# A change to a kernel

A Trainium2 kernel in raw Bass. Each change is traced through the code before it is run; then its result is given, and at the end why.

## The inputs

From the reference program:

~~~python
kernel_name = 'mk_pixart_resid_d2_seqx_r4_68aa6a'
~~~

The reference program's inputs, by name, type and shape:

~~~text
x: float32 [16, 256, 256]
cond_1024: float32 [16, 256]
ctx_1024: float32 [16, 256, 256]
L0_xcond_W: float32 [256, 256]
L0_xcond_U: float32 [256, 256]
L0_ffn_Win: float32 [256, 64]
L0_ffn_bin_: float32 [64]
L0_ffn_W1: float32 [64, 16]
L0_ffn_b1: float32 [64, 16]
L0_ffn_W2: float32 [64, 16]
L0_ffn_b2: float32 [64]
L0_ffn_Wout: float32 [64, 256]
L0_ffn_bout: float32 [256]
L1_xcond_attn1_wq: float32 [256, 1024]
L1_xcond_attn1_wk: float32 [256, 1024]
L1_xcond_attn1_wv: float32 [256, 1024]
L1_xcond_attn1_wo: float32 [1024, 256]
L1_xcond_attn1_bo: float32 [256]
L1_xcond_attn2_wq: float32 [256, 1024]
L1_xcond_attn2_wk: float32 [256, 1024]
L1_xcond_attn2_wv: float32 [256, 1024]
L1_xcond_attn2_wo: float32 [1024, 256]
L1_xcond_attn2_bo: float32 [256]
L1_xcond_ff_w1: float32 [256, 2048]
L1_xcond_ff_b1: float32 [2048]
L1_xcond_ff_w2: float32 [1024, 256]
L1_xcond_ff_b2: float32 [256]
L1_xcond_norm1_w: float32 [256, 512]
L1_xcond_norm1_b: float32 [512]
L1_xcond_norm2_w: float32 [256, 512]
L1_xcond_norm2_b: float32 [512]
L1_xcond_norm3_w: float32 [256, 512]
L1_xcond_norm3_b: float32 [512]
L1_ffn_router_w: float32 [8, 256]
L1_ffn_wg: float32 [8, 256, 1024]
L1_ffn_wu: float32 [8, 256, 1024]
L1_ffn_wd: float32 [8, 1024, 256]
~~~

## The kernel

This version passes the check below. Parts that the changes do not touch are left out, as marked.

~~~python
from contextlib import ExitStack, contextmanager
import concourse.bass as bass
from concourse import mybir
ALU = mybir.AluOpType
ACT = mybir.ActivationFunctionType
AX = mybir.AxisListType
F32 = mybir.dt.float32
F32R = mybir.dt.float32r
U32 = mybir.dt.uint32
BF16 = mybir.dt.bfloat16
P = 128
class Tally:
# ... lines 13 to 15 left out
    def next(self, more=1):
        self.n += more
        return self.base + self.n
# ... lines 19 to 21 left out
def repeat(eng, times, tallies, per):
    before = [(t, t.base, t.n) for t in tallies]
    with eng.Fori(0, times) as i:
# ... lines 25 to 28 left out
        for t, base, n in before:
            assert t.n == per.get(t, 0), (t.n, per.get(t, 0), tallies.index(t))
    for t, base, n in before:
        t.base, t.n = base, n + times * per.get(t, 0)
def build(nc, x_in, cond_in, ctx_in, L0W, L0U, Win, bin_, W1, b1, W2, b2, Wout, bout,
          wq1, wk1, wv1, wo1, bo1, wq2, wk2, wv2, wo2, bo2, ffw1, ffb1, ffw2, ffb2,
          n1w, n1b, n2w, n2b, n3w, n3b, router_w, wg, wu, wd, out):
    B, S, D = x_in.shape
    DK = D // P
    BT = S // P
    GB = 2
# ... lines 40 to 50 left out
    E = router_w.shape[0]
    NFE = wg.shape[2] // P
    CAP = int(1.25 * B * S / E)
    ET = CAP // P
    EH = CAP // 2
    SLOTS = E * CAP
    BLOCKS = SLOTS // P
    EPS = 1e-5
    assert GS == 512 and 2 * M == P and CAP % P == 0 and EH <= 512 and E % 2 == 0
    fac2_dram = nc.dram_tensor("cond_rows", [2, B, D], F32).ap()
    ROW = D + E
# ... lines 62 to 66 left out
    with ExitStack() as ctx:
# ... lines 68 to 71 left out
        bank = [ctx.enter_context(nc.psum_tensor(f"bank{i}", [P, 512], F32)) for i in range(8)]
# ... lines 73 to 83 left out
        ident = sb("ident", [P, P])
# ... lines 85 to 113 left out
        def carve(tensor, sizes):
            at, views = 0, []
            for n in sizes:
                views.append(tensor[:, at:at + n])
                at += n
            assert at <= tensor.shape[1], at
# ... lines 120 to 133 left out
        def as_f32(ap):
            return ap.bitcast(F32)
# ... lines 136 to 187 left out
        raw_hi = sem("raw_hi")
# ... lines 189 to 201 left out
        raw = [t[:, :, :].rearrange("p t d -> p (t d)") for t in (xg, z, hat, ctx_nat)]
# ... lines 203 to 208 left out
        def raw_sources(i):
            if i < 2 * HP:
                a, cols = i // HP, slice(i % HP * P, (i % HP + 1) * P)
# ... lines 212 to 214 left out
        pieces = []
        for a, (wv, wo) in enumerate(((wv1, wo1), (wv2, wo2))):
            pieces += [(wv[k * P:(k + 1) * P, :], wv_p[a][0][:, k, :], wv_p[a][1][:, k, :]) for k in range(DK)]
            pieces += [(wo[j * 512:(j + 1) * 512, :].rearrange("(h p) n -> p h n", p=P),
                        wo_p[a][0][:, j * 1024:(j + 1) * 1024], wo_p[a][1][:, j * 1024:(j + 1) * 1024]) for j in range(2)]
        pieces += [(ffw2[j * 512:(j + 1) * 512, :].rearrange("(h p) n -> p h n", p=P),
# ... lines 221 to 228 left out
        def small_loads(eng):
            for n, v in enumerate((bout, bo1, bo2, ffb2)):
# ... lines 231 to 234 left out
            for half in range(2):
                rows = slice(half * M, (half + 1) * M)
# ... lines 237 to 250 left out
        def turned_ctx(act, g, k):
            act.wait_ge(ctx_turned, DK * g + k + 1)
            act.activation(ctxT[:, k, :], bank[6][:, :], ACT.Copy).then_inc(ctx_saved, 1)
        def turn_tiles(pe, src, k, b):
            for t in range(GT):
                last = pe.transpose(bank[b][:, t * P:(t + 1) * P], src[:, t, k * P:(k + 1) * P], ident[:, :])
# ... lines 257 to 263 left out
        def front_sp(sp):
# ... lines 265 to 272 left out
            sp.dma_start(fac2_dram.rearrange("w b d -> b w d"), as_f32(row_parts)).then_inc(rows_moved, 16)
            sp.wait_ge(rows_moved, 16)
            sp.dma_start(as_f32(fac_rows), fac2_dram.rearrange("w b d -> w (b d)")).then_inc(rows_moved, 16)
            def load_raw(i):
                dst = raw_tile[i % RT].rearrange("p (w k n) -> p w k n", w=2, k=DK)
                for w, cols in enumerate(raw_sources(IN_FRONT[i])):
                    sp.dma_start(dst[:, w], cols).then_inc(rawt_loaded[i % RT], 16)
            def store_cut(i):
                sp.wait_ge(tile_cut, i + 1)
                sp.dma_start(cut_tiles[IN_FRONT[i]], as_f32(cut_flat[i % CR])).then_inc(tile_stored[i % CR], 16)
                if i + RT < len(IN_FRONT):
                    load_raw(i + RT)
            def load_piece(j):
                src = pieces[j][0]
                dst = staged[j] if len(src.shape) == 2 else staged[j].rearrange("p (h n) -> p h n", h=4)
                sp.dma_start(dst, src).then_inc(raw_in[j % 4], 16)
# ... lines 289 to 300 left out
            for g in range(G):
# ... lines 302 to 311 left out
                else:
                    for _ in range(8):
                        next(small, None)
                for i in cuts_of[g]:
                    store_cut(i)
            assert next(small, None) is None
# ... lines 318 to 323 left out
            for n, w in enumerate((n1w, n2w, n3w)):
# ... lines 325 to 327 left out
            for j in range(EARLY + 3, len(pieces)):
                sp.wait_ge(raw_lo, j - 2)
                load_piece(j)
        def lo_of(pool, lo, rough, hi, done):
            n = lo.shape[1]
            for o in range(0, n, 256):
                last = pool.tensor_tensor(lo[:, o:o + 256], rough[:, o:o + 256], as_f32(hi[:, o:o + 256]), ALU.subtract)
            last.then_inc(done, 1)
        def front_pool(pool):
            pool.memset(ident[:, :], 0.0).then_inc(const_set, 1)
# ... lines 338 to 341 left out
            pool.affine_select(out=ident[:, :], in_=ident[:, :], compare_op=ALU.not_equal, fill=1.0, base=0,
# ... lines 343 to 352 left out
            for g in range(G):
                if g + 2 < G:
                    power(g + 2)
                for i in cuts_of[g]:
                    pool.wait_ge(cut_hi, i + 1)
                    hi, lo = cut_parts(i)
                    lo_of(pool, lo, raw_tile[i % RT], hi, tile_cut)
                if 2 <= g < EARLY + 2:
                    j = g - 2
                    pool.wait_ge(raw_hi, j + 1)
                    lo_of(pool, pieces[j][2], staged[j], pieces[j][1], raw_lo)
        def front_act(act):
            def turned(g):
                act.wait_ge(tr_done, 2 * (g + 1))
                act.activation(nT[:, 1, :], bank[1][:, :], ACT.Copy).then_inc(hT_saved, 1)
            def tile_hi(i):
# ... lines 369 to 371 left out
                act.activation(cut_parts(i)[0], raw_tile[i % RT], ACT.Copy).then_inc(cut_hi, 1)
            def piece_hi(j):
# ... lines 374 to 377 left out
                act.activation(pieces[j][1], staged[j], ACT.Copy).then_inc(raw_hi, 1)
# ... lines 379 to 383 left out
            for g in range(G):
# ... lines 385 to 393 left out
                for b in range(GB):
                    act.wait_ge(s_done, GB * g + b + 1)
                    act.activation(attn[:, (GT * g + b * DK) * D:(GT * g + (b + 1) * DK) * D], bank[4 + b][:, :],
                                   ACT.Copy).then_inc(s_saved, 1)
# ... lines 398 to 407 left out
        def front_pe(pe):
            pe.wait_ge(const_set, 6)
            pe.wait_ge(lead_loaded, 16 * 3)
            for k in range(DK):
                pe.transpose(bank[0][:, k * B:(k + 1) * B], cond_nat[:, k * P:(k + 1) * P], ident[0:B, 0:B])
            for k in range(DK):
                last = pe.transpose(bank[0][:, 64 + k * E:64 + (k + 1) * E], router_nat[:, k * P:(k + 1) * P],
                                    ident[0:E, 0:E])
# ... lines 416 to 421 left out
            def turn(g):
                pe.wait_ge(hat_ready, GT * (g + 1))
                for k in range(DK):
                    for t in range(GT):
                        last = pe.transpose(bank[k][:, t * P:(t + 1) * P], hat[:, t, k * P:(k + 1) * P], ident[:, :])
                    last.then_inc(tr_done, 1)
            def sums(k):
                for c in range(PAIRS):
                    pe.wait_ge(exps_ready, PAIRS * k + c + 1)
                    for b in range(2):
                        last = pe.matmul(bank[2 + k][:, 0:D], ident[:, :], attn_pair(k, c)[:, b, :], start=(c == 0 and b == 0),
                                         stop=(c == PAIRS - 1 and b == 1))
                last.then_inc(sum_done, 1)
            def biases(g):
                for b in range(GB):
                    at = (GB * g + b) * D
                    last = pe.matmul(bank[2 + b][:, :].rearrange("p (t n) -> p t n", t=BT), ones_p,
                                     fac_rows[:, at:at + D].unsqueeze(1).to_broadcast([2, BT, D]), start=(g > 0),
# ... lines 440 to 472 left out
            pe.transpose(bank[7][:, 0:BIASES], bias_rows, ident[0:BIASES, 0:BIASES]).then_inc(emb_done, 1)
# ... lines 474 to 490 left out
        def piece_lo(dve, j):
            dve.wait_ge(raw_hi, j + 1)
            dve.tensor_tensor(pieces[j][2], staged[j], as_f32(pieces[j][1]), ALU.subtract).then_inc(raw_lo, 1)
# ... lines 494 to 501 left out
        def front_dve(dve):
# ... lines 503 to 510 left out
            def apply(g):
                dve.wait_ge(rstd_ready, g + 1)
                for t in range(GT):
                    dve.tensor_scalar(hat[:, t, :], xbuf[g % 2][:, t, :], aggr[:, t, 0:1], rstd[:, t:t + 1], ALU.subtract,
# ... lines 515 to 534 left out
            dve.tensor_tensor(row_parts[:, 1, :], bank[7][0:B, 0:D], as_f32(row_parts[:, 0, :]), ALU.subtract).then_inc(rows_hi, 1)
# ... lines 536 to 548 left out
            for k in range(DK):
                for c in range(PAIRS):
                    dve.tensor_tensor(attn_pair(k, c), attn_pair(k, c), col_k[k].unsqueeze(1).to_broadcast([P, 2, D]),
                                      ALU.subtract).then_inc(shifted, 1)
# ... lines 553 to 562 left out
            for i in LATE:
                dve.wait_ge(cut_hi, i + 1)
                hi, lo = cut_parts(i)
                dve.tensor_tensor(lo, raw_tile[i % RT], as_f32(hi), ALU.subtract).then_inc(tile_cut, 1)
# ... lines 567 to 636 left out
        RINGS = 4
# ... lines 638 to 671 left out
        act_routed = sem("act_routed")
        found = sem("found")
        iota_set = sem("iota_set")
        pre_done = sem("pre_done")
        place_ready = sem("place_ready")
        inverted = sem("inverted")
        w_stored = sem("w_stored")
        slots_ready = sem("slots_ready")
        expert_cut = carve(parts, [2 * DK * NFE * P] * 2 + [NFE * D] * 2 + [DK * CAP] * 2 + [NFE * CAP] * 2)
# ... lines 681 to 688 stand in the diff
        xg2 = flat(xgs[1])
        expert_i = xg2[:, 0:NT * E].bitcast(INT).rearrange("p (t e) -> p t e", t=NT)
        token_i = xg2[:, 256:256 + NT].bitcast(INT)
        token_f = xg2[:, 288:288 + NT]
        top_p, top_w = (xg2[:, 320 + 64 * i:384 + 64 * i].rearrange("p (c t) -> p c t", c=2) for i in two)
        by_token = xg2[:, 448:448 + 4 * NT].rearrange("p (c t) -> p c t", c=4)
        thr, part, room = (xg2[:, 576 + E * i:576 + E * (i + 1)] for i in range(3))
        thr_q, flag_q, passed, *_ = (xg2[:, 600 + i:601 + i] for i in range(8))
        trial, chosen, counted_here, base, *held = (xg2[:, 4 * i:4 * i + 4] for i in range(6))
# ... lines 698 to 704 left out
        SPARE_T = (CAP + P) // P
# ... lines 706 to 728 left out
        assert P % E == 0 and NT * E % P == 0
# ... lines 730 to 744 left out
        LEAPS = (32, 8, 2)
        QUARTERINGS = 11
        COUNTS = len(LEAPS) + 1 + QUARTERINGS + 1
# ... lines 748 to 753 left out
        def routing_constants(dve):
# ... lines 755 to 761 left out
            dve.tensor_scalar(tile_b, token_f, token_f[:, 0:1], 1.0 / P, ALU.subtract, ALU.mult)
            dve.tensor_scalar(next_p, token_f[:, 0:1], 1.0, None, ALU.add)
            dve.tensor_tensor(less, upper[:, :], ones[:, :], ALU.subtract)
            dve.memset(first_t, 1.0).then_inc(consts_set, 1)
            dve.tensor_reduce(pick, ident[:, :].rearrange("p (a b) -> p b a", b=E), AX.X, ALU.add).then_inc(consts_set, 1)
# ... lines 767 to 769 left out
            for i, leap in enumerate(LEAPS[1:] + (1,)):
# ... lines 771 to 779 left out
        with nc.Block() as block:
            @block.sync
            def _(sp):
                def load_tile(n):
# ... lines 784 to 794 left out
                    if n in FRESH:
                        dst = fresh_raw(n).rearrange("p (w k n) -> p w k n", w=2, k=DK)
                        if n == FRESH[0]:
                            sp.wait_ge(raw_lo, len(pieces))
# ... lines 799 to 802 left out
                        for w, cols in enumerate(raw_sources(i)):
                            sp.dma_start(dst[:, w], cols).then_inc(rawt_loaded[fresh_at(n) % RT], 16)
                    else:
                        sp.dma_start(as_f32(tile_flat[n % NR]), cut_tiles[i]).then_inc(tile_loaded[n % NR], 16)
                def tile_of(r):
                    return (r // (2 * HP)) * HP + r % HP if r < SL else 2 * HP + (r - SL) % NF
                def store_fresh(n):
                    p = fresh_at(n)
                    sp.wait_ge(tile_cut, p + 1)
                    sp.dma_start(cut_tiles[tile_of(n)], as_f32(tile_flat[n % NR])).then_inc(tile_stored[p % CR], 16)
# ... lines 813 to 850 left out
            def _(pool):
                mine = []
                var, ve, xe = (Tally(mine) for _ in range(3))
                def power(r):
                    pool.wait_ge(varB_ready, var.next())
                    pool.tensor_scalar(veps[:, r], aggr[:, r, 1], EPS, None, ALU.add).then_inc(veps_ready, 1)
                    pool.wait_ge(veps_ready, ve.next())
                    pool.tensor_tensor(rstd[:, r], veps[:, r], minus_half[:, r], ALU.pow).then_inc(rstdB_ready, 1)
                every = slice(0, GT)
                def lane_slice(l):
                    return slice(BT * l, BT * (l + 1))
                def add_bias(dst, src, n):
                    tiles = dst.shape[1]
                    return pool.tensor_tensor(dst, src, bias_bc[:, n, :].unsqueeze(1).to_broadcast([P, tiles, D]), ALU.add)
                def ctx_lo(g):
                    for k in range(DK):
                        pool.wait_ge(ctx_hi, DK * g + k + 1)
                        pool.tensor_tensor(ctx_p[1][:, k, :], ctxT[:, k, :], as_f32(ctx_p[0][:, k, :]),
                                           ALU.subtract).then_inc(ctx_cut, 1)
# ... lines 870 to 875 left out
                def x2_power():
                    for l in two:
                        r, n = lane_slice(l), slice(GT + BT * l, GT + BT * (l + 1))
                        pool.wait_ge(varB_ready, var.next())
                        pool.tensor_scalar(x2_var[:, n], x2_aggr[:, r, 1], 1.0 + EPS, EPS * EPS, ALU.mult,
                                           ALU.add).then_inc(x2_veps_ready, 1)
                        pool.wait_ge(x2_veps_ready, xe.next())
                        pool.tensor_tensor(x2_rstd[:, n], x2_var[:, n], minus_half[:, 0:BT], ALU.pow).then_inc(x2_scaled, 1)
                def x2_apply(g):
                    pool.tensor_scalar(x2_var[:, 0:GT], x2_aggr[:, :, 1], EPS, None, ALU.add).then_inc(x2_veps_ready, 1)
                    pool.wait_ge(x2_veps_ready, xe.next())
                    pool.tensor_tensor(x2_rstd[:, 0:GT], x2_var[:, 0:GT], minus_half[:, :], ALU.pow).then_inc(x2_veps_ready, 1)
                    pool.wait_ge(x2_veps_ready, xe.next())
                    for t in range(GT):
                        last = pool.tensor_scalar(hat[:, t, :], xgs[g % 2][:, t, :], x2_aggr[:, t, 0:1], x2_rstd[:, t:t + 1],
                                                  ALU.subtract, ALU.mult)
                    last.then_inc(hat_started, 1)
                def fresh_lo(n):
                    p, (hi, lo) = fresh_at(n), fresh_parts(n)
                    pool.wait_ge(tile_cut, p)
                    pool.wait_ge(cut_hi, p + 1)
                    lo_of(pool, lo, fresh_raw(n), hi, tile_cut)
# ... lines 898 to 933 left out
                pool.wait_ge(raw_lo, len(pieces))
# ... lines 935 to 939 left out
            def _(act):
                def hi_ctx(g):
                    for k in range(DK):
                        act.wait_ge(ctx_saved, DK * g + k + 1)
                        act.activation(ctx_p[0][:, k, :], ctxT[:, k, :], ACT.Copy).then_inc(ctx_hi, 1)
                def turned_x1(g, l):
                    act.wait_ge(x1_turned, 2 * g + l + 1)
                    act.activation(nTB[:, :, l * S:(l + 1) * S], bank[7][:, :].rearrange("p (k n) -> p k n", k=DK),
                                   ACT.Copy).then_inc(x1T_saved, 1)
                def turned_x3(g, k, b):
                    act.wait_ge(x3_turned, DK * g + k + 1)
                    act.activation(nT3[:, k, :], bank[b][:, :], ACT.Copy).then_inc(x3T_saved, 1)
# ... lines 952 to 968 left out
                def gated_hi_of(g, u):
                    act.wait_ge(gated_sum, UNITS * g + u + 1)
                    act.activation(gated_p[u % RINGS][0], bank[up_bank(u)][:, 0:S], ACT.Copy).then_inc(gated_hi, 1)
# ... lines 972 to 974 left out
                def lane_hi(n, l, b):
                    act.wait_ge(modulated, n)
                    act.activation(h_p[0][:, :, l * S:(l + 1) * S], bank[b][:, :].rearrange("p (k n) -> p k n", k=DK),
                                   ACT.Copy).then_inc(h_hi_ready, 1)
                def save_qk(g, s):
                    N, b = SL * g + s, qk_bank(s)
                    act.wait_ge(qk_done, N + 1)
                    act.activation(qk_p[N % 2][0][:, 0:S], b[:, 0:S], ACT.Copy, scale=SCALE)
                    act.activation(qk_p[N % 2][0][:, S:2 * S], b[:, S:2 * S], ACT.Copy).then_inc(qk_hi, 1)
                def exps(g, s, u):
                    N = SL * g + s
# ... lines 986 to 990 left out
                def save_pT(g, s, u):
                    act.wait_ge(pT_done, 2 * (SL * g + s) + u + 1)
                    act.activation(pT[u][:, :, :], bank[2 + u][:, :].rearrange("p (k q) -> p k q", k=BT),
                                   ACT.Copy).then_inc(pT_saved, 1)
                def save_v(g, s):
                    act.wait_ge(v_done, (SL - 1) * g + s + 2)
                    act.activation(v_at[(s // 2 + 1) % 2][:, s % 2, :], bank[5][:, 0:2 * P], ACT.Copy).then_inc(v_ready, 1)
                def o_hi(g, s):
                    act.wait_ge(o_done, SL * g + s + 1)
                    act.activation(o_p[0], bank[5][:, S:2 * S], ACT.Copy).then_inc(o_hi_ready, 1)
                def fresh_hi(n):
                    p, (hi, lo) = fresh_at(n), fresh_parts(n)
                    act.wait_ge(rawt_loaded[p % RT], 32 * (p // RT + 1))
                    act.activation(hi, fresh_raw(n), ACT.Copy).then_inc(cut_hi, 1)
# ... lines 1005 to 1050 left out
                def begin(g):
                    save_qk(g, 0)
                    act.wait_ge(v_done, (SL - 1) * g + 1)
                    act.activation(v_at[0][:, :, :], bank[3][:, :].rearrange("p (t n) -> p t n", t=BT),
                                   ACT.Copy).then_inc(v_ready, 1)
# ... lines 1056 to 1087 left out
                for j in range(EARLY + 3, len(pieces)):
# ... lines 1089 to 1102 left out
            def _(pe):
                def l0_out(g, l):
# ... lines 1105 to 1109 left out
                    for t in range(BT):
                        for k in range(DK):
                            at = ((GB * g + l) * DK + k) * D
                            last = pe.matmul(bank[6][:, t * D:(t + 1) * D],
                                             ctxT[:, k, l * S + t * P:l * S + (t + 1) * P], attn[:, at:at + D],
# ... lines 1115 to 1148 left out
                def turn_one(l, src, into):
                    for k in range(DK):
                        for t in range(BT):
                            last = pe.transpose(bank[into][:, (k * BT + t) * P:(k * BT + t + 1) * P],
                                                src[:, l * BT + t, k * P:(k + 1) * P], ident[:, :])
                    return last
                def turn_lane(l, src, into):
                    turn_one(l, src, into).then_inc(lane_turned, 1)
# ... lines 1157 to 1174 left out
                def proj_qk(g, s):
# ... lines 1176 to 1178 left out
                    cols = slice(l * S, (l + 1) * S)
                    for w, src in ((0, h_p), (1, keys[a])):
                        for k in range(DK):
                            for n, (i, j) in enumerate(PASSES):
                                last = pe.matmul(b[:, w * S:(w + 1) * S], tile[i][:, w, k, :],
                                                 src[j][:, k, cols], start=(k == 0 and n == 0),
                                                 stop=(k == DK - 1 and n == 2))
                    last.then_inc(qk_done, 1)
                def proj_v(m, t, b, o):
                    q, pairs = divmod(m, HP // 2)
                    a, at = q // 2, lane_of(q) * S + t * P
                    for k in range(DK):
                        for n, (i, j) in enumerate(PASSES):
                            last = pe.matmul(bank[b][:, o:o + 2 * P], keys[a][i][:, k, at:at + P],
# ... lines 1193 to 1195 left out
                def scores(g, s):
                    N = SL * g + s
                    for t in range(BT):
                        for n, (i, j) in enumerate(PASSES):
                            for u in two:
                                rows = slice(u * DH, (u + 1) * DH)
# ... lines 1202 to 1205 left out
                def turn_probs(N):
                    for u in two:
                        for k in range(BT):
                            for t in range(BT):
                                last = pe.transpose(bank[2 + u][:, k * S + t * P:k * S + (t + 1) * P],
                                                    probs[N % 2][u][:, t, k * P:(k + 1) * P], ident[:, :])
# ... lines 1212 to 1219 left out
                def attend_out(g, s):
# ... lines 1221 to 1223 left out
                    for t in range(BT):
                        for n, (part, w) in enumerate(PASSES):
                            last = pe.matmul(bank[6 + lane_of(q)][:, t * D:(t + 1) * D], o_p[part][:, t * P:(t + 1) * P],
# ... lines 1227 to 1235 left out
                def slot(g, s):
                    N = SL * g + s
# ... lines 1238 to 1311 left out
                def up(g, u):
                    tile = tile_in(PER * g + SL + u)
                    l = u // NF
                    cols = slice(l * S, (l + 1) * S)
                    for w in (1, 0):
                        for k in range(DK):
                            for n, (i, j) in enumerate(PASSES):
# ... lines 1319 to 1321 left out
                def down(g, u):
                    l, f = divmod(u, NF)
                    pe.wait_ge(gated_ready, UNITS * g + max(u, 1) + 1)
                    for t in range(BT):
                        for n, (i, j) in enumerate(PASSES):
# ... lines 1327 to 1373 left out
            def _(dve):
                mine = []
                own, rs, zo = (Tally(mine) for _ in range(3))
                def of(buffer):
                    return lambda t: buffer[:, t, :]
                def stats_of(tiles, src):
                    for t in tiles:
                        dve.bn_stats(stats[:, t, :], src(t)).then_inc(ln_own, 1)
                    dve.wait_ge(ln_own, own.next(len(tiles)))
# ... lines 1383 to 1385 left out
                def apply_to(tiles, src, dst, normed):
                    dve.wait_ge(rstdB_ready, rs.next())
                    for t in tiles:
                        last = dve.tensor_scalar(dst(t), src(t), aggr[:, t, 0:1], rstd[:, t:t + 1], ALU.subtract, ALU.mult)
                    last.then_inc(normed, 1)
                def add_lane(l, dst, src):
                    part = dst[:, l * BT:(l + 1) * BT, :].rearrange("p t d -> p (t d)")
                    dve.tensor_tensor(part, part, src[:, :], ALU.add).then_inc(z_own, 1)
                    zo.next()
# ... lines 1395 to 1397 left out
                def modulate(n, norm, b, batch):
                    dve.wait_ge(lane_turned, n)
                    for k in range(DK):
                        part = bank[b][:, k * S:(k + 1) * S]
                        last = dve.tensor_scalar(part, part, emb[:, norm, k, batch:batch + 1],
                                                 emb[:, norm, DK + k, batch:batch + 1], ALU.mult, ALU.add)
                    last.then_inc(modulated, 1)
                def lane_lo(n, l, b):
                    dve.wait_ge(h_hi_ready, n)
                    cols = slice(l * S, (l + 1) * S)
                    dve.tensor_tensor(h_p[1][:, :, cols], bank[b][:, :].rearrange("p (k n) -> p k n", k=DK),
                                      as_f32(h_p[0][:, :, cols]), ALU.subtract).then_inc(h_ready, 1)
# ... lines 1410 to 1424 left out
                def o_lo(N):
                    dve.wait_ge(o_hi_ready, N + 1)
                    dve.tensor_tensor(o_p[1], bank[5][:, S:2 * S], as_f32(o_p[0]), ALU.subtract).then_inc(o_ready, 1)
                def qk_lo(g, s):
                    N, b = SL * g + s, qk_bank(s)
                    dve.wait_ge(qk_hi, N + 1)
                    hi, lo = qk_p[N % 2]
                    dve.scalar_tensor_tensor(lo[:, 0:S], b[:, 0:S], SCALE, as_f32(hi[:, 0:S]), ALU.mult, ALU.subtract)
                    dve.tensor_tensor(lo[:, S:2 * S], b[:, S:2 * S], as_f32(hi[:, S:2 * S]),
                                      ALU.subtract).then_inc(qk_ready, 1)
# ... lines 1435 to 1464 left out
                def slot(g, s):
                    N = SL * g + s
# ... lines 1467 to 1488 left out
                    if g == 0 and s + 4 in FRESH[HP // 2:]:
                        p, (hi, lo) = fresh_at(s + 4), fresh_parts(s + 4)
                        dve.wait_ge(tile_cut, p)
                        dve.wait_ge(cut_hi, p + 1)
                        dve.tensor_tensor(lo, fresh_raw(s + 4), as_f32(hi), ALU.subtract).then_inc(tile_cut, 1)
                    if q:
                        turn_step(g, q - 1, j)
                    else:
# ... lines 1497 to 1508 left out
                        elif j == 4 and g:
                            dve.wait_ge(rstdB_ready, rs.next())
# ... lines 1511 to 1540 left out
                def x3_aggr():
                    dve.wait_ge(ln_own, own.next(GT))
# ... lines 1543 to 1545 left out
                def x3_apply(t):
                    return dve.tensor_scalar(ctx_nat[:, t, :], z[:, t, :], aggr[:, t, 0:1], rstd[:, t:t + 1],
                                             ALU.subtract, ALU.mult)
                def add_x1(g, l):
# ... lines 1550 to 1552 left out
                    part = xgs[g % 2][:, l * BT:(l + 1) * BT, :].rearrange("p t d -> p (t d)")
                    dve.tensor_tensor(part, part, bank[x1_bank(g, l)][:, :], ALU.add).then_inc(x1_added, 1)
# ... lines 1555 to 1564 left out
                def x2_stats(g, l):
# ... lines 1566 to 1568 left out
                    dve.wait_ge(ln_own, own.next(BT))
# ... lines 1570 to 1582 left out
                def first_norm(g, l):
                    dve.wait_ge(x2_scaled, 2 * g + l + 1)
                    for t in lane_tiles(l):
                        last = dve.tensor_scalar(ctx_nat[:, t, :], xgs[g % 2][:, t, :], x2_aggr[:, t, 0:1],
                                                 x2_rstd[:, GT + t:GT + t + 1], ALU.subtract, ALU.mult)
                    last.then_inc(first_normed, 1)
                def gated(g, u):
                    f = u % NF
                    dve.wait_ge(gelu_ready, UNITS * g + u + 1)
                    part = bank[up_bank(u)][:, 0:S]
                    dve.scalar_tensor_tensor(part, part, ffb1_sb[:, f:f + 1], gelu[u % 2], ALU.add,
                                             ALU.mult).then_inc(gated_sum, 1)
                def gated_lo(g, u):
                    hi, lo = gated_p[u % RINGS]
                    dve.wait_ge(gated_hi, UNITS * g + u + 1)
                    dve.tensor_tensor(lo, bank[up_bank(u)][:, 0:S], as_f32(hi), ALU.subtract).then_inc(gated_ready, 1)
# ... lines 1599 to 1697 left out
                for j in range(EARLY + 3, len(pieces)):
# ... lines 1699 to 1713 left out
        with nc.Block() as block:
            @block.sync
            def _(sp):
                for j, (src, _, _) in enumerate(first):
                    sp.dma_start(raw[j], src).then_inc(raw_in[j], 16)
# ... lines 1719 to 1722 left out
            def _(act):
                act.wait_ge(shifted_lg, 1)
                act.activation(ex, tmp, ACT.Exp).then_inc(act_routed, 1)
                for j, (_, hi, _) in enumerate(first):
                    act.wait_ge(raw_in[j], 16 * (len(pieces[j::4]) + 1))
                    act.activation(hi, raw[j], ACT.Copy).then_inc(raw_hi, 1)
                for c in range(2):
                    act.wait_ge(place_ready, placed_at(c * NT // BATCH) - 1)
                    act.activation(at_block[:, c * NT:(c + 1) * NT, 0, :], hot, ACT.Copy,
                                   scale=next_p).then_inc(act_routed, 1)
            @block.tensor
            def _(pe):
                pe.wait_ge(found, WEIGHED)
                for j in range(TURNED):
                    last = pe.transpose(bank[4][:, j * P:(j + 1) * P],
                                        wm.rearrange("p t e -> p (t e)")[:, j * P:(j + 1) * P], ident[:, :])
                last.then_inc(turned_r, 1)
                for n in range(COUNTS):
# ... lines 1741 to 1743 left out
                pe.transpose(bank[5][:, 0:P], thr_q[:, 0:1].to_broadcast([P, P]), ident[:, :]).then_inc(turned_r, 1)
                pe.wait_ge(found, PARTS)
                pe.matmul(bank[6][:, 0:E], ones[:, :], part[:, :], start=True, stop=True).then_inc(turned_r, 1)
                for n, mask in enumerate((eqm, keep)):
# ... lines 1748 to 1767 left out
            def _(dve):
# ... lines 1769 to 1773 left out
                lmax, lsum, lrec, first = (by_token[:, i, :] for i in range(4))
                link(dve.tensor_reduce(lmax, logits[:, :, :], AX.X, ALU.max))
                dve.tensor_tensor(tmp, logits[:, :, :], over_e(lmax), ALU.subtract).then_inc(shifted_lg, 1)
# ... lines 1777 to 1780 left out
                for c, (p, onehot) in enumerate(((prob, oh1), (tmp2, oh2))):
# ... lines 1782 to 1786 left out
                    link(dve.tensor_reduce(first, cand, AX.X, ALU.min))
                    link(dve.tensor_tensor(onehot, iota_e, over_e(first), ALU.is_equal))
                link(dve.tensor_tensor(lsum, top_p[:, 0, :], top_p[:, 1, :], ALU.add))
                link(dve.tensor_scalar(lsum, lsum, 1e-6, None, ALU.add))
                link(dve.reciprocal(lrec, lsum))
                for c in range(2):
                    link(dve.tensor_tensor(top_w[:, c, :], top_p[:, c, :], lrec, ALU.mult))
                dve.tensor_tensor(memb, oh1, oh2, ALU.add)
                dve.tensor_tensor(tmp, oh1, over_e(top_w[:, 0, :]), ALU.mult)
                link(dve.tensor_tensor(tmp2, oh2, over_e(top_w[:, 1, :]), ALU.mult))
                link(dve.tensor_tensor(weight_e, tmp, tmp2, ALU.add))
                link(dve.scalar_tensor_tensor(tmp, weight_e, TINY, weight_e, ALU.is_ge, ALU.mult))
                dve.scalar_tensor_tensor(wm, memb, -1.0, tmp, ALU.add, ALU.add).then_inc(found, 1)
# ... lines 1800 to 1810 stand in the diff
                    return bank[(counts[0] - 1) % 2][:, js[0]:js[-1] + 1]
                link(dve.memset(counted_here, 0.0))
                for i, js in enumerate((range(0, 4), range(1, 4), range(1, 4), range(1, 2))):
                    n = slice(js[-1] + 1 - len(js) if i else 1, js[-1] + 1)
                    count(js)
                    link(dve.tensor_copy(chosen[:, 0:1], trial[:, 0:1]))
                    got = counted_of(js)
                    if i == 0:
                        dve.tensor_scalar(flag_q, got[:, 0:1], float(CAP), 1.0, ALU.is_ge, ALU.mult)
                        got = got[:, 1:4]
                    link(dve.scalar_tensor_tensor(chosen[:, n], got, float(CAP), trial[:, n], ALU.is_ge, ALU.mult))
# ... lines 1822 to 1826 left out
                for i in range(QUARTERINGS + 1):
                    now, then = held[i % 2], held[1 - i % 2]
                    last = i == QUARTERINGS
                    js = range(1 if last else 3)
                    count(js)
                    if not last:
                        link(dve.tensor_scalar(then[:, 0:3], now[:, 0:3], 0.5 if i == QUARTERINGS - 1 else 0.25, None, ALU.mult))
                        link(dve.tensor_scalar(base[:, 0:3], then[:, 0:3], thr_q, None, ALU.add))
                    link(dve.tensor_scalar(chosen[:, 0:len(js)], counted_of(js), float(CAP), 0.0, ALU.is_ge, ALU.add,
                                           accum_out=passed))
                    if not last:
                        dve.scalar_tensor_tensor(trial[:, 0:3], now[:, 0:1].to_broadcast([P, 3]), passed, base[:, 0:3],
# ... lines 1839 to 1844 stand in the diff
                dve.tensor_reduce(part[:, :], ge.rearrange("p t e -> p e t"), AX.X, ALU.add).then_inc(found, 1)
                dve.wait_ge(turned_r, PARTS)
                dve.tensor_scalar(room[:, :], bank[6][:, 0:E], -1.0, float(CAP), ALU.mult, ALU.add)
                def rank_of(n):
                    dve.tensor_tensor_scan(run.rearrange("p t e -> p (t e)"), first_t.rearrange("p t e -> p (t e)"),
                                           by_e.rearrange("p t e -> p (t e)"), 0.0, ALU.mult, ALU.add).then_inc(found, 1)
                    dve.wait_ge(pre_done, n + 1)
                    return bank[2 + n][:, 0:NT * E].rearrange("p (t e) -> p t e", t=NT)
                dve.tensor_tensor(eqm, wm, over_t(thr[:, :]), ALU.is_equal).then_inc(found, 1)
# ... lines 1854 to 1859 left out
                link(dve.scalar_tensor_tensor(slot_e, iota_e, float(CAP), rank, ALU.mult, ALU.add))
# ... lines 1861 to 1866 left out
                for c, onehot in enumerate((oh1, oh2)):
# ... lines 1868 to 1877 left out
                for c in range(2):
                    mine = slice(c * NT, (c + 1) * NT)
# ... lines 1880 to 1900 left out
                dve.scalar_tensor_tensor(empty.rearrange("p (e t) -> p e t", e=E), in_tile.rearrange("p (e t) -> p e t", e=E), 0.0,
                                         spare.unsqueeze(2).to_broadcast([P, E, ET]), ALU.is_equal, ALU.mult)
# ... lines 1903 to 1905 left out
        x_in_e = [sem(f"x_in_e{t}") for t in range(ET)]
# ... lines 1907 to 1912 left out
        turned_e = sem("turned_e")
        xT_hi = sem("xT_hi")
        xT_cut = sem("xT_cut")
# ... lines 1916 to 1918 left out
        act_hi = sem("act_hi")
        act_cut = sem("act_cut")
        down_done = sem("down_done")
        eo_saved = [sem("eo_saved_dve"), sem("eo_saved_act")]
        eo_added = sem("eo_added")
        raw_gu, raw_down, x_e = carve(attn, [4 * PIECE, 2 * PIECE, ET * ROW])
        x_e = x_e.rearrange("p (t d) -> p t d", t=ET)
        RING_U = 3
        silu = [flat(z)[:, r * EH:(r + 1) * EH] for r in range(RING_U)]
# ... lines 1928 to 1935 stand in the diff
        def piece(t, j):
            return t[:, j * PIECE:(j + 1) * PIECE]
        with nc.Block() as block:
            @block.sync
            def _(sp):
                sources = (wg.rearrange("e (k p) n -> p (e k) n", p=P), wu.rearrange("e (k p) n -> p (e k) n", p=P),
                           wd.rearrange("e (f p) n -> p (e f) n", p=P))
                def load_gu(e):
                    for n in range(2):
                        sp.dma_start(raw_gu[:, n * 2 * PIECE:(n + 1) * 2 * PIECE].rearrange("p (k n) -> p k n", k=DK),
                                     sources[n][:, e * DK:(e + 1) * DK, :]).then_inc(gu_loaded, 16)
                def load_down(e):
                    sp.dma_start(raw_down.rearrange("p (f n) -> p f n", f=NFE),
                                 sources[2][:, e * NFE:(e + 1) * NFE, :]).then_inc(down_loaded, 16)
                load_down(0)
                load_gu(1)
                for e in range(1, E):
                    if e > 1:
                        sp.wait_ge(gu_cut, 4 * (e - 1))
# ... lines 1955 to 1960 stand in the diff
                    for t in range(ET):
                        n = e * ET + t
                        pool.indirect_dma_start(x_e[:, t, :], None, x3n_dram[:, :],
                                                bass.IndirectOffsetOnAxis(ap=slot_token[:, n:n + 1], axis=0)).then_inc(x_in_e[t], 16)
                def take_weights(e):
                    for t in range(ET):
                        pool.wait_ge(x_in_e[t], 16 * (e + 1))
                    pool.tensor_scalar(slot_weight[:, e * ET:(e + 1) * ET], x_e[:, :, D + e], 0.0, None,
                                       ALU.add).then_inc(w_taken, 1)
                    pool.wait_ge(w_taken, e + 1)
                def scatter(e):
                    for t in range(ET):
                        n = e * ET + t
                        if n:
                            pool.wait_ge(eo_added, 16 * n)
                        pool.wait_ge(*saved_at(e, t))
                        pool.indirect_dma_start(out_rows, bass.IndirectOffsetOnAxis(ap=slot_token[:, n:n + 1], axis=0),
                                                eo_tile[t], None, compute_op=ALU.add).then_inc(eo_added, 16)
                def cut_next(e):
                    for j in (1, 3):
# ... lines 1981 to 1987 stand in the diff
                    cut_down(e + 1)
                def cut_down(e):
                    pool.wait_ge(down_loaded, 16 * (e + 1))
                    if e:
                        pool.wait_ge(down_done, ET * e)
                    pool.tensor_tensor(down_p[0], raw_down, ones[:, 0:1].to_broadcast([P, NFE * D]), ALU.mult).then_inc(down_hi, 1)
                    pool.wait_ge(down_hi, e + 1)
                    pool.tensor_tensor(down_p[1], raw_down, as_f32(down_p[0]), ALU.subtract).then_inc(down_cut, 1)
# ... lines 1996 to 2017 stand in the diff
                        act.wait_ge(up_done, up.next())
                        act.activation(silu[r], bank[GATE[r]][:, 0:EH], ACT.Silu).then_inc(silu_ready, 1)
                        act.wait_ge(act_product, ap_.next())
                        o = f * CAP + h * EH
                        act.activation(act_p[0][:, o:o + EH], bank[UP[r]][:, 0:EH], ACT.Copy).then_inc(act_hi, 1)
                    if more:
                        act.wait_ge(gu_loaded, gl.next(32))
                        for j in range(4):
                            act.activation(piece(gu_p[0], j), piece(raw_gu, j), ACT.Copy).then_inc(gu_hi, 1)
                        hi_xT()
                    act.wait_ge(w_taken, e + 1)
                    if e:
                        act.wait_ge(eo_added, 16 * ET * e)
                    for t in (1, 3):
                        act.wait_ge(down_done, dn.next(2))
                        act.activation(eo_tile[t], bank[DOWN[t]][:, 0:D], ACT.Copy,
                                       scale=slot_weight[:, e * ET + t:e * ET + t + 1]).then_inc(eo_saved[1], 1)
                    dn.next()
                hi_xT()
                for e in range(E):
                    expert(e, e < E - 1)
            @block.tensor
            def _(pe):
                mine = []
                xl, xc, gc, dc, ac = (Tally(mine) for _ in range(5))
                def turn():
                    n = xl.next(16)
# ... lines 2045 to 2065 stand in the diff
                            for k in range(DK):
                                for m, (i, j) in enumerate(PASSES):
                                    o = (n * DK + k) * PIECE + f * P
                                    last = pe.matmul(bank[b][:, 0:EH], gu_p[i][:, o:o + P],
                                                     xT_p[j][:, k * CAP + h * EH:k * CAP + (h + 1) * EH],
                                                     start=(k == 0 and m == 0), stop=(k == DK - 1 and m == 2))
                        last.then_inc(up_done, 1)
                    for t in range(ET):
                        if t == 0:
                            pe.wait_ge(act_cut, ac.next())
                            pe.wait_ge(down_cut, dc.next())
                        for f in range(NFE):
                            if t == 0 and f == NFE - 1:
                                pe.wait_ge(act_cut, ac.next(2))
                            for m, (i, j) in enumerate(PASSES):
                                o = f * CAP + t * P
                                last = pe.matmul(bank[DOWN[t]][:, 0:D], act_p[i][:, o:o + P],
                                                 down_p[j][:, f * D:(f + 1) * D],
                                                 start=(f == 0 and m == 0), stop=(f == NFE - 1 and m == 2))
                        last.then_inc(down_done, 1)
                        if more and t == 0:
                            turn()
                turn()
                for e in range(E):
                    expert(e, e > 0, e < E - 1)
            @block.vector
            def _(dve):
# ... lines 2093 to 2101 stand in the diff
                        f, h, r = u // 2, u % 2, u % RING_U
                        dve.wait_ge(silu_ready, sl.next())
                        up = bank[UP[r]][:, 0:EH]
                        dve.tensor_tensor(up, up, silu[r], ALU.mult).then_inc(act_product, 1)
                        dve.wait_ge(act_hi, ah.next())
                        o = f * CAP + h * EH
                        dve.tensor_tensor(act_p[1][:, o:o + EH], up, as_f32(act_p[0][:, o:o + EH]),
                                          ALU.subtract).then_inc(act_cut, 1)
                    if more:
                        for j in (0, 2):
                            dve.wait_ge(gu_hi, gh.next(1 if j == 0 else 2))
                            dve.tensor_tensor(piece(gu_p[1], j), piece(raw_gu, j), as_f32(piece(gu_p[0], j)),
                                              ALU.subtract).then_inc(gu_cut, 1)
                        gh.next()
                        lo_xT()
                    dve.wait_ge(w_taken, e + 1)
                    if e:
                        dve.wait_ge(eo_added, 16 * ET * e)
                    for t in (0, 2, 4):
                        dve.wait_ge(down_done, dn.next(2 if t else 1))
# ... lines 2122 to 2130 stand in the diff
_INS = ['x', 'cond_1024', 'ctx_1024', 'L0_xcond_W', 'L0_xcond_U', 'L0_ffn_Win', 'L0_ffn_bin_', 'L0_ffn_W1',
        'L0_ffn_b1', 'L0_ffn_W2', 'L0_ffn_b2', 'L0_ffn_Wout', 'L0_ffn_bout', 'L1_xcond_attn1_wq',
        'L1_xcond_attn1_wk', 'L1_xcond_attn1_wv', 'L1_xcond_attn1_wo', 'L1_xcond_attn1_bo', 'L1_xcond_attn2_wq',
        'L1_xcond_attn2_wk', 'L1_xcond_attn2_wv', 'L1_xcond_attn2_wo', 'L1_xcond_attn2_bo', 'L1_xcond_ff_w1',
        'L1_xcond_ff_b1', 'L1_xcond_ff_w2', 'L1_xcond_ff_b2', 'L1_xcond_norm1_w', 'L1_xcond_norm1_b',
        'L1_xcond_norm2_w', 'L1_xcond_norm2_b', 'L1_xcond_norm3_w', 'L1_xcond_norm3_b', 'L1_ffn_router_w',
        'L1_ffn_wg', 'L1_ffn_wu', 'L1_ffn_wd']
def kernel(**inputs):
    import numpy as _np
# ... lines 2140 to 2151 left out
~~~

## The check

Each version is built for the chip and then run in the instruction-level simulator with its race detector on. The run must end, and the outputs must be finite and agree with the reference within bounds. A version can fail by a data race, a semaphore race, a deadlock, NaN or inf, wrong values, a read of memory that it has not written, or a refusal by the build. The simulator fills memory that was never written with NaN and refuses most reads of bytes that still belong to an earlier tile.

## Change 1, to the kernel above

~~~diff
--- before.py
+++ after.py
@@ -681,8 +681,11 @@
         gu_p, down_p, xT_p, act_p = (expert_cut[2 * i:2 * i + 2] for i in range(4))
         first_cut = sem("first_cut")
         PIECE = 1024
+        QUARTER = PIECE // 4
+        QUARTERS = 2 * DK * 4
         first = [(w[0, k * P:(k + 1) * P, :], *(part[:, (n * DK + k) * PIECE:(n * DK + k + 1) * PIECE] for part in gu_p))
                  for n, w in enumerate((wg, wu)) for k in range(DK)]
+        first_tiles = first
         (prob, eqm, cand, oh1, oh2, wm, memb, ge, keep, first_t, by_e, run, turned, iota_e, slot_e, tmp, tmp2, iota100,
          ex, less_t) = [c.rearrange("p (t e) -> p t e", t=NT) for c in carve(arena, [NT * E] * 20)]
         INT = mybir.dt.int32
@@ -1800,11 +1803,16 @@
                 dve.wait_ge(turned_r, WEIGHED)
                 link(dve.tensor_copy(wm_turned, bank[4][:, 0:NT * E]))
                 counts = [0]
+                def first_lo(n):
+                    (_, hi, lo), at = first_tiles[n // 4], slice(n % 4 * QUARTER, (n % 4 + 1) * QUARTER)
+                    dve.wait_ge(raw_hi, len(pieces) + n // 4 + 1)
+                    dve.tensor_tensor(lo[:, at], raw[n // 4][:, at], as_f32(hi[:, at]), ALU.subtract).then_inc(first_cut, 1)
                 def count(js):
                     for j in js:
                         last = dve.tensor_scalar(at_least[j], wm_turned, trial[:, j:j + 1], 0.0, ALU.is_ge, ALU.add,
                                                  accum_out=counted_here[:, j:j + 1])
                     last.then_inc(part_q_ready, 1)
+                    first_lo(counts[0])
                     counts[0] += 1
                 def counted_of(js):
                     dve.wait_ge(counted_q, counts[0])
@@ -1839,6 +1847,8 @@
                                                  ALU.mult, ALU.add)
                     link(dve.scalar_tensor_tensor(thr_q, now[:, 0:1], passed, thr_q, ALU.mult, ALU.add))
                 dve.tensor_tensor(thr_q[:, :], thr_q[:, :], flag_q[:, :], ALU.mult).then_inc(found, 1)
+                for n in range(COUNTS, QUARTERS):
+                    first_lo(n)
                 dve.wait_ge(turned_r, THRESHOLDS)
                 link(dve.tensor_copy(thr[:, :], bank[5][:, 0:E]))
                 link(dve.tensor_tensor(ge, wm, over_t(thr[:, :]), ALU.is_gt))
@@ -1928,8 +1938,10 @@
         eo_tile = [hat[:, t, :] if t < GT else ctx_nat[:, t - GT, :] for t in range(ET)]
         GATE, UP = (0, 1, 4), (2, 3, 5)
         DOWN = (7, 0, 1, 2, 3)
-        TURN = ((4, 0, 512), (5, 512, 512), (6, 1024, DK * CAP - 1024))
-        assert ET == len(DOWN) and DK * CAP > 1024
+        FRONT_T = (ET + 1) // 2
+        TURN = [(4 + k, 0, k * CAP, FRONT_T * P) for k in range(DK)]
+        TURN += [(6, k * (ET - FRONT_T) * P, k * CAP + FRONT_T * P, (ET - FRONT_T) * P) for k in range(DK)]
+        assert ET == len(DOWN) and FRONT_T * P >= EH and (ET - FRONT_T) * P * DK <= 512
         UPS = 2 * NFE
         def saved_at(e, t):
             return (eo_saved[1], ET // 2 * e + t // 2 + 1) if t % 2 else (eo_saved[0], (ET + 1) // 2 * e + t // 2 + 1)
@@ -1955,6 +1967,7 @@
                         load_gu(e)
                     sp.wait_ge(down_cut, e)
                     load_down(e)
+                sp.wait_ge(eo_added, 16 * ET * E)
             @block.gpsimd
             def _(pool):
                 def gather(e):
@@ -1981,7 +1994,7 @@
                         pool.wait_ge(gu_hi, 4 * e + j + 1)
                         pool.tensor_tensor(piece(gu_p[1], j), piece(raw_gu, j), as_f32(piece(gu_p[0], j)),
                                            ALU.subtract).then_inc(gu_cut, 1)
-                    pool.wait_ge(turned_e, e + 2)
+                    pool.wait_ge(turned_e, 2 * (e + 2))
                     take_weights(e + 1)
                     if e + 2 < E:
                         gather(e + 2)
@@ -1996,22 +2009,22 @@
                 pool.wait_ge(w_stored, 16)
                 gather(0)
                 cut_down(0)
-                pool.wait_ge(turned_e, 1)
+                pool.wait_ge(turned_e, 2)
                 take_weights(0)
                 gather(1)
                 for e in range(E - 1):
                     cut_next(e)
                     scatter(e)
                 scatter(E - 1)
-                pool.wait_ge(eo_added, 16 * ET * E)
             @block.scalar
             def _(act):
                 mine = []
                 tu, up, ap_, gl, dn = (Tally(mine) for _ in range(5))
                 def hi_xT():
-                    act.wait_ge(turned_e, tu.next())
-                    for b, o, n in TURN:
-                        act.activation(xT_p[0][:, o:o + n], bank[b][:, 0:n], ACT.Copy).then_inc(xT_hi, 1)
+                    for i, (b, at, o, n) in enumerate(TURN):
+                        if i % DK == 0:
+                            act.wait_ge(turned_e, tu.next())
+                        act.activation(xT_p[0][:, o:o + n], bank[b][:, at:at + n], ACT.Copy).then_inc(xT_hi, 1)
                 def expert(e, more):
                     for u in range(UPS):
                         f, h, r = u // 2, u % 2, u % RING_U
@@ -2045,21 +2058,22 @@
                     for t in range(ET):
                         pe.wait_ge(x_in_e[t], n)
                         for k in range(DK):
-                            c = k * ET + t
-                            last = pe.transpose(bank[4 + c // 4][:, (c % 4) * P:(c % 4 + 1) * P], x_e[:, t, k * P:(k + 1) * P],
-                                                ident[:, :])
-                    last.then_inc(turned_e, 1)
+                            b, c = (4 + k, t) if t < FRONT_T else (6, k * (ET - FRONT_T) + t - FRONT_T)
+                            last = pe.transpose(bank[b][:, c * P:(c + 1) * P], x_e[:, t, k * P:(k + 1) * P], ident[:, :])
+                        if t in (FRONT_T - 1, ET - 1):
+                            last.then_inc(turned_e, 1)
                 def expert(e, cut_here, more):
                     if cut_here:
                         pe.wait_ge(gu_cut, gc.next(4))
                     else:
-                        pe.wait_ge(first_cut, len(first))
-                    pe.wait_ge(xT_cut, xc.next(3))
+                        pe.wait_ge(first_cut, QUARTERS)
                     if e:
                         for t in (ET - 2, ET - 1):
                             pe.wait_ge(*saved_at(e - 1, t))
                     for u in range(UPS):
                         f, h, r = u // 2, u % 2, u % RING_U
+                        if u < 2:
+                            pe.wait_ge(xT_cut, xc.next(DK))
                         if u >= RING_U:
                             pe.wait_ge(act_cut, ac.next())
                         for n, b in ((0, GATE[r]), (1, UP[r])):
@@ -2093,9 +2107,9 @@
                 mine = []
                 xh, sl, ah, gh, dn = (Tally(mine) for _ in range(5))
                 def lo_xT():
-                    for b, o, n in TURN:
+                    for b, at, o, n in TURN:
                         dve.wait_ge(xT_hi, xh.next())
-                        dve.tensor_tensor(xT_p[1][:, o:o + n], bank[b][:, 0:n], as_f32(xT_p[0][:, o:o + n]),
+                        dve.tensor_tensor(xT_p[1][:, o:o + n], bank[b][:, at:at + n], as_f32(xT_p[0][:, o:o + n]),
                                           ALU.subtract).then_inc(xT_cut, 1)
                 def expert(e, more):
                     for u in range(UPS):
@@ -2122,9 +2136,6 @@
                         n = e * ET + t
                         dve.tensor_scalar(eo_tile[t], bank[DOWN[t]][:, 0:D], slot_weight[:, n:n + 1], None,
                                           ALU.mult).then_inc(eo_saved[0], 1)
-                dve.wait_ge(raw_hi, len(pieces) + len(first))
-                for j, (_, hi, lo) in enumerate(first):
-                    dve.tensor_tensor(lo, raw[j], as_f32(hi), ALU.subtract).then_inc(first_cut, 1)
                 lo_xT()
                 for e in range(E):
                     expert(e, e < E - 1)
~~~

### Trace

1. Hunks in order.
 - Names `QUARTER`, `QUARTERS`, `first_tiles` appear.
 - The routing Vector program gains `first_lo(n)`, which reads `raw` and gu_p hi, writes gu_p lo and increments `first_cut`. It is called in each `count` and in a tail loop.
 - `TURN` becomes four entries over banks 4, 5, 6, with offset `at`.
 - The final `eo_added` wait moves from GpSimd to Sync.
 - `turned_e` counts two per turn; GpSimd waits 2 and 2*(e+2).
 - `hi_xT`, `turn`, `lo_xT` follow the new layout.
 - The `xT_cut` wait splits over u=0 and u=1.
 - The old four `first` subtractions leave the expert Vector program.

2. Constants. `ET == len(DOWN)` gives ET=5, CAP=640, EH=320. `attend_out` and the two-bank turns fit DK=2, D=256. PIECE=1024 is a 1024-column row, so NFE=8 and UPS=16. `first` has 4 tiles, QUARTERS=2*2*4=16 and QUARTER=256. COUNTS = 3+1+11+1 = 16.

3. How many times does `count` run? The first loop has four js ranges, so 4; the second is `range(QUARTERINGS + 1)`, so 12. That is 16 calls, and `first_lo(counts[0])` runs before the increment, with n=0..15. `range(COUNTS, QUARTERS)` is empty. First trip: tile 0, columns 0:256. Middle n=7: tile 1, 768:1024. Last n=15: tile 3, 768:1024. `first_cut` ends at 16, which `pe.wait_ge(first_cut, QUARTERS)` asks for.

4. Does the local name `first` break it? The routing Vector program rebinds `first` to a slice of `by_token`, but `first_lo` uses `first_tiles`, bound in `build` to the tile list. `raw`, `pieces` and `first_cut` also come from `build`. The name resolves to the right list.

5. Is the hi part ready? `first_lo(n)` waits `raw_hi >= len(pieces) + n//4 + 1`. ScalarE raises `raw_hi` once per tile after waiting `raw_in[j]`, so the raw data has landed as well. A possible cycle: ScalarE first waits `shifted_lg`, which Vector raises well before the counts, and reaches `place_ready` only after its four copies. Sync issues the four loads with no wait. No cycle forms.

6. Does an extra Vector instruction between `last.then_inc(part_q_ready, 1)` and the following work disturb counts? It writes only gu_p lo and increments only `first_cut`. `counted_of` still waits on `counts[0]` after the increment, and the bank index is unchanged. Both inputs are SBUF at partition 0, so the quadrant hang is out.

7. Could routing buffers lie in gu_p[1], columns 4096:8192 of `parts`? The visible ones come from `arena` and `xgs[1]`. The places of `at_block`, `wm_turned` and `at_least` are left out. Nothing printed puts one there.

8. Do removed orders matter? The raw tiles are reused as `silu` (z) and `eo_tile` (hat, ctx_nat). ScalarE writes `silu` after `up_done`, which PE raises after `first_cut` reached 16. The `eo_tile` writes come later still, after `down_done`. That reuse is ordered.

9. `TURN` by hand, with FRONT_T=3: (4,0,0,384), (5,0,640,384), (6,0,384,256), (6,256,1024,256). PE writes t=0..2 to bank 4+k at t*128. For t=3,4 it writes bank 6 at c=0,1 for k=0 and c=2,3 for k=1. These match `at` 0 and 256, and destinations k*640+384 match the k*CAP+t*P layout. Both asserts hold: 384>=320 and 512<=512.

10. `turned_e`: increments fall at t=2, k=1 and t=4, k=1. PE matmuls complete in program order, so the first covers banks 4 and 5. ScalarE waits at i=0 and i=2, and reads banks 4 and 5 while PE writes bank 6. GpSimd's 2, then 4 for e=0, then 2*(e+2), each cover the whole turn before `gather` overwrites `x_e`.

11. `xT_cut`: four per expert. PE takes two at u=0, whose columns 0:320 of each k lie in the front 384. It takes two more at u=1, which needs 320:640. u=2 uses banks 4 and 5, already released. Banks 0 and 2 at u=0 are released by `saved_at(e-1, 3)`, still waited first.

12. Can `turn` in the down phase overwrite banks 4 and 5 early? The `ac` waits total 13+1+2=16 before t=0 ends, so all `act_cut` are in; bank reads by both engines are over. The overwrite of `xT_p` by ScalarE follows `turned_e`, after every up matmul.

13. Bank 6 is now shared by entries 2 and 3. ScalarE raises `xT_hi` after entry 2, then reads columns 256:512; Vector may then read 0:256. Is this a conflict? Neither writes, so no value depends on the order. The Trainium skill's PSUM page, however, says reads against reads on one bank and quadrant also collide on the chip. By rough times Vector finishes entries 0 and 1 while ScalarE is in entry 3, so overlap is possible. The old `TURN` had one bank per entry. Whether the race detector counts two reads is not shown; as a memory race, it needs a write. This stays open as the main risk.

14. Liveness: PE gives `turned_e` after down t=0; ScalarE copies, Vector subtracts, then both pass to `down_done`. Vector's `lo_xT` does not wait on anything PE gives later. At the start PE turns, ScalarE and Vector cut, and PE waits 2 then 4. No cycle.

15. The final wait: Sync waits `eo_added >= 16*ET*E` after its last load. GpSimd's scatters never depend on that wait. `scatter` keeps one DMA in flight on this semaphore, since `pool.wait_ge(eo_added, 16 * n)` precedes each, so the total is unambiguous, and the block still ends only after the last write landed.

16. Weighing: counts, layouts, waits and reuse all close. The riskiest new access is the bank 6 read pair; its bytes are closed against PE by `act.wait_ge(turned_e, tu.next())`, with only the read/read bank overlap unsettled. If it fails, a bank conflict is the likeliest form. A pass is forecast with moderate confidence.

Verdict before the run: it passes the check (chance of passing: 66 in 100).

### Result

The version failed with a data race.

~~~text
PsumBankConflict: PSUM bank conflict (core 0): DVE READ(bank6) and the earlier Activation READ(bank6) both use PSUM bank 6, partitions 0-31, and nothing orders them: the earlier instruction is Activation instruction #3125 and engine DVE is only synchronized with Activation instructions through #3124.
Prior Instruction I-33981 : ACT Activation out=[dt.float32r@parts_set+13312:[[30208, 128], [1, 256]]] in=[dt.float32@bank6_set+256:[[512, 128], [1, 256]], 0, 1, 0] func=ActivationFunctionType.Copy  update:S[xT_hi]++1
Current Instruction I-37409 : DVE TensorTensor wait:S[xT_hi]>=3 out=[dt.float32r@parts_set+13952:[[30208, 128], [1, 256]]] in=[dt.float32@bank6_set:[[512, 128], [1, 256]], dt.float32@parts_set+12672:[[30208, 128], [1, 256]]] op=AluOpType.subtract  update:S[xT_cut]++1
~~~

## Trying a fix

Step 13 found this fault. Activation #3125 is entry 3's copy at `bank6_set+256`; the DVE subtraction is entry 2 at `bank6_set`, waiting only for `S[xT_hi]>=3`, hence ordered through #3124. Entry 2 must wait for both bank 6 copies, a count of 4.

~~~diff
--- before.py
+++ after.py
@@ -2108,6 +2108,7 @@
                 xh, sl, ah, gh, dn = (Tally(mine) for _ in range(5))
                 def lo_xT():
-                    for b, at, o, n in TURN:
-                        dve.wait_ge(xT_hi, xh.next())
+                    for i, (b, at, o, n) in enumerate(TURN):
+                        if i <= DK:
+                            dve.wait_ge(xT_hi, xh.next(DK if i == DK else 1))
                         dve.tensor_tensor(xT_p[1][:, o:o + n], bank[b][:, at:at + n], as_f32(xT_p[0][:, o:o + n]),
                                           ALU.subtract).then_inc(xT_cut, 1)
~~~

The Vector waits become 1, 2 and 4 in each turn, still four counts per expert, so both ScalarE reads of bank 6 end before the first Vector read there. Banks 4 and 5 keep their early release. ScalarE waits for nothing from Vector between its four copies, so no cycle appears. The remaining risk is a later fault the first one hid, perhaps a left-out buffer sharing columns with the lo parts of `gu_p`. Chance of passing: 86 in 100.

The patched version passed the check.

The run confirms that waiting for both bank 6 copies orders the pair, and that the forecast's guess at a left-out buffer sharing columns with the lo parts of `gu_p` did not show as a fault; the patched version was not run on a chip. The patch cures the fault. It gives up only the overlap of ScalarE's fourth copy with Vector's third subtraction.

## Why change 1 failed

The Trainium skill's PSUM page gives the rule that decides the case: two engines must not access one bank and quadrant at once, reads included, even at disjoint columns. The old `TURN` had one bank per entry, so each `xT_hi` wait closed its bank. A chip would be harmed if the reads overlap: that page measured an error and mostly wrong read data.

The trace in hindsight. Step 13 found the exact pair and then let it go. It says "Neither writes, so no value depends on the order" and "as a memory race, it needs a write". The page it cites in the same step contradicts the first: colliding readers mostly get wrong data. The second holds for a memory race in the narrow sense only: the result shows that the check fails two unordered reads of one PSUM bank as a data race too. Its timing guess was not needed, because the absence of an edge was enough.

Step 16 is right that `act.wait_ge(turned_e, tu.next())` closes the bytes against PE, and that a bank conflict is the likeliest failure. That wait says nothing of ScalarE against Vector, so its claim that "counts, layouts, waits and reuse all close" is false for the waits. A certain gap was thus ranked as an unsettled risk under a forecast of a pass.

The counts of 16 quarters, the layout in step 9 and the `act_cut` sum in step 12 recount correctly. The patched version keeps all three and passes with only the Vector wait changed.

To carry over. When a change lets two engines use one PSUM bank and quadrant, check that each access by one is ordered before or after each access by the other. Where pieces are handed from ScalarE to VectorE, a wait that covers only the piece being read leaves ScalarE's later accesses to that bank unordered, unless ScalarE first waits, directly or through another engine, for the Vector read. Two reads at disjoint columns still conflict.
